# A change to a kernel

A Trainium2 kernel in Tile. Each change is traced through the code before it is run; then its result is given, and at the end why.

## The inputs

From the reference program:

~~~python
kernel_name = 'mk_recurrent_d1_jaxref_r4_19e06c'
def setup_inputs(seed: int=0):
    np.random.seed(seed)
    _w = jnp.asarray
    def _L0_attn_setup():
        import jax, jax.numpy as jnp
        import numpy as np
        EMBED_DIM = 256
        NUM_HEADS = 16
        CONTEXT = 250
        MAX_PERIOD = 10000.0
        HEAD_DIM = EMBED_DIM // NUM_HEADS
        def _apply_rope(q, k):
            B, H, T, D = q.shape
            ds = jnp.arange(D // 2, dtype=jnp.float32)
            freqs = jnp.exp(ds * (-np.log(MAX_PERIOD) * 2.0 / D))
            ts = jnp.arange(T, dtype=jnp.float32)
            ang = ts[:, None] * freqs[None, :]
            cos = jnp.cos(ang)
            sin = jnp.sin(ang)
            def rot(x):
                xr = x.reshape(B, H, T, D // 2, 2)
                xa, xb = (xr[..., 0], xr[..., 1])
                ya = xa * cos - xb * sin
                yb = xa * sin + xb * cos
                return jnp.stack([ya, yb], axis=-1).reshape(B, H, T, D)
            return (rot(q), rot(k))
        key = jax.random.key(seed)
        k1, k2, k3 = jax.random.split(key, 3)
        B, T = (2, 512)
        query = jax.random.normal(k1, (B, T, EMBED_DIM), jnp.float32)
        in_proj_w = jax.random.normal(k2, (3 * EMBED_DIM, EMBED_DIM), jnp.float32) * EMBED_DIM ** (-0.5)
        out_proj_w = jax.random.normal(k3, (EMBED_DIM, EMBED_DIM), jnp.float32) * EMBED_DIM ** (-0.5)
        return {'query': query, 'in_proj_w': in_proj_w, 'out_proj_w': out_proj_w}
    _L0_attn_in = _L0_attn_setup()
    def _L0_ffn_setup():
        import jax, jax.numpy as jnp
        import numpy as np
        import math
        D_IN = 256
        FEATURES = (1024, 1024, 256)
        BATCH, SEQ = (8, 512)
        def _conn_dense(kernel_bool, x):
            w = jnp.where(kernel_bool, jnp.float32(1.0), jnp.float32(-1.0))
            return x @ w
        key = jax.random.key(seed)
        kx, kk0, kk1, kk2 = jax.random.split(key, 4)
        x = jax.random.normal(kx, (BATCH, SEQ, D_IN), dtype=jnp.float32)
        k0 = jax.random.randint(kk0, (2 * D_IN, FEATURES[0]), 0, 2).astype(jnp.bool_)
        k1 = jax.random.randint(kk1, (FEATURES[0], FEATURES[1]), 0, 2).astype(jnp.bool_)
        k2 = jax.random.randint(kk2, (FEATURES[1], FEATURES[2]), 0, 2).astype(jnp.bool_)
        s0 = jnp.asarray(1.0 / math.sqrt(2 * D_IN), dtype=jnp.float32)
        s1 = jnp.asarray(1.0 / math.sqrt(FEATURES[0]), dtype=jnp.float32)
        s2 = jnp.asarray(1.0 / math.sqrt(FEATURES[1]), dtype=jnp.float32)
        return {'x': x, 'k0': k0, 'k1': k1, 'k2': k2, 's0': s0, 's1': s1, 's2': s2}
    _L0_ffn_in = _L0_ffn_setup()
    _d = {'L0_attn_query': _L0_attn_in['query'], 'L0_attn_in_proj_w': _L0_attn_in['in_proj_w'], 'L0_attn_out_proj_w': _L0_attn_in['out_proj_w'], 'L0_ffn_k0': _L0_ffn_in['k0'], 'L0_ffn_k1': _L0_ffn_in['k1'], 'L0_ffn_k2': _L0_ffn_in['k2'], 'L0_ffn_s0': _L0_ffn_in['s0'], 'L0_ffn_s1': _L0_ffn_in['s1'], 'L0_ffn_s2': _L0_ffn_in['s2']}
    _x0 = _d['L0_attn_query']
    _d['L0_attn_query'] = jax.random.normal(jax.random.fold_in(jax.random.key(seed), 1), (8, 512, 256), dtype=_x0.dtype)
    del _x0
    return _d
~~~

## The kernel

This version passes the check below.

~~~python
import heapq
import itertools
from contextlib import ExitStack
import concourse.bass as bass
import concourse.tile as tile
from concourse import mybir
from concourse.bass import ds, ts
from concourse.masks import make_identity
from concourse._compat import with_exitstack
F32 = mybir.dt.float32
F32R = mybir.dt.float32r
F16 = mybir.dt.float16
U8 = mybir.dt.uint8
AF = mybir.ActivationFunctionType
ALU = mybir.AluOpType
HEADS = 16
CONTEXT = 250
MAX_PERIOD = 10000.0
EPS = 1e-5
MASKED = -1e30
LEAST, MOST = 1e-20, 1e30
LEAST_VAR = 1e-11
X_SCALE, W1_SCALE = 2.0 ** 7, 2.0 ** -10
@with_exitstack
def tile_attention_times_gated_ffn(
    ctx: ExitStack,
    tc: tile.TileContext,
    x: bass.AP,
    x_t: bass.AP,
    w_qkv: bass.AP,
    w_o: bass.AP,
    k0: bass.AP,
    k1: bass.AP,
    k2: bass.AP,
    s: bass.AP,
    rope: bass.AP,
    out_t: bass.AP,
):
    nc = tc.nc
    P = 128
    B, T, E = x.shape
    H = HEADS
    D = E // H
    NT = T // P
    EC = E // P
    F0, F1 = k0.shape[1], k1.shape[1]
    NF0, NF1 = F0 // P, F1 // P
    SEEN = (CONTEXT + P) // 2 * 2
    WIN = 3 * P
    NG = H // 4
    assert CONTEXT <= 2 * P and D == 16 and EC == 2 and NT == 4 and NG == 4
    const = ctx.enter_context(tc.tile_pool(name="const", bufs=1))
    xpool = ctx.enter_context(tc.tile_pool(name="xpool", bufs=1))
    one = ctx.enter_context(tc.tile_pool(name="one", bufs=1))
    stacks = ctx.enter_context(tc.tile_pool(name="stacks", bufs=2))
    turned = ctx.enter_context(tc.tile_pool(name="turned", bufs=1))
    work = ctx.enter_context(tc.tile_pool(name="work", bufs=2))
    small = ctx.enter_context(tc.tile_pool(name="small", bufs=4))
    hpool = ctx.enter_context(tc.tile_pool(name="hpool", bufs=1))
    probs = ctx.enter_context(tc.tile_pool(name="probs", bufs=2))
    dram = ctx.enter_context(tc.tile_pool(name="dram", bufs=2, space=bass.MemoryType.DRAM))
    PSUM = bass.MemoryType.PSUM
    ps_s = ctx.enter_context(tc.tile_pool(name="ps_s", bufs=2, space=PSUM))
    ps_o = ctx.enter_context(tc.tile_pool(name="ps_o", bufs=1, space=PSUM))
    ps_m = ctx.enter_context(tc.tile_pool(name="ps_m", bufs=3, space=PSUM))
    xs = {}
    def load_x(b, t):
        xs[b, t] = xpool.tile([P, E], F32, tag=f"x{t}", name=f"x_{b}_{t}")
        queue = nc.scalar if b == 0 and t >= NT // 2 else nc.sync
        queue.dma_start(xs[b, t], x[b, ts(t, P), :])
    raw = ctx.enter_context(ExitStack())
    raw_pool = raw.enter_context(tc.tile_pool(name="raw", bufs=1))
    s_sb = const.tile([P, 5], F32, name="s_sb")
    first_half, second_half = s_sb[:, 3:4], s_sb[:, 4:5]
    wqkv_sb = const.tile([P, EC, 3 * E], F32, name="wqkv_sb")
    wo_sb = const.tile([P, EC, E], F32, name="wo_sb")
    rope_sb = const.tile([P, 2, T], F32, name="rope_sb")
    kb0 = raw_pool.tile([P, 2 * EC, F0], U8, name="kb0")
    kb1 = raw_pool.tile([P, NF0, F1], U8, name="kb1")
    kb2 = raw_pool.tile([P, NF1, E], U8, name="kb2")
    for t in range(NT):
        load_x(0, t)
    nc.scalar.dma_start(s_sb, s)
    for n in (1, 0, 2):
        nc.scalar.dma_start(
            wqkv_sb[:, :, ts(n, E)], w_qkv[:, ts(n, E)].rearrange("(c p) f -> p c f", p=P)
        )
    nc.sync.dma_start(kb0, k0.rearrange("(c p) f -> p c f", p=P))
    nc.sync.dma_start(rope_sb, rope.rearrange("i p t -> p i t"))
    nc.scalar.dma_start(kb1, k1.rearrange("(c p) f -> p c f", p=P))
    nc.sync.dma_start(kb2, k2.rearrange("(c p) f -> p c f", p=P))
    nc.sync.dma_start(wo_sb, w_o.rearrange("(c p) f -> p c f", p=P))
    ident = const.tile([P, P], F32, name="ident")
    make_identity(nc, ident)
    ones = const.tile([P, NT], F32, name="ones")
    nc.gpsimd.memset(ones, 1.0)
    minus_half = const.tile([P, NT], F32, name="minus_half")
    nc.gpsimd.memset(minus_half, -0.5)
    v_pad = const.tile([P, NT, H // 2, 3, D], F32, name="v_pad")
    nc.gpsimd.memset(v_pad, 1.0)
    counts = const.tile([P, 3 * B], F32, name="counts")
    moments = const.tile([P, 2, 32], F32, name="moments")
    nc.gpsimd.memset(moments, 0.0)
    w0, w1, w2 = (
        {
            p: const.tile(shape, dt, name=f"w{i}{p}_sb")
            for p, dt in (("h", F16), ("l", F32R))
        }
        for i, shape in enumerate(([P, EC, F0], [P, NF0, F1], [P, NF1, E]))
    )
    sgn = const.tile([P, 3], F32, name="sgn")
    sgnx = const.tile([P, 1], F32, name="sgnx")
    sgn2 = const.tile([P, 3], F32, name="sgn2")
    sgnn = const.tile([P, 3], F32, name="sgnn")
    scales = const.tile([P, 2], F32, name="scales")
    def signs():
        nc.vector.tensor_scalar(sgn2, s_sb[:, 0:3], 0.0, None, ALU.is_gt)
        nc.vector.tensor_scalar(sgnn, s_sb[:, 0:3], 0.0, None, ALU.is_lt)
        nc.vector.tensor_tensor(sgn, sgn2, sgnn, ALU.subtract)
        nc.vector.tensor_scalar(sgnx, sgn[:, 0:1], X_SCALE, None, ALU.mult)
        nc.vector.tensor_scalar(sgn2, sgn, 2.0 * W1_SCALE, None, ALU.mult)
        nc.vector.tensor_scalar(sgnn, sgn, -W1_SCALE, None, ALU.mult)
    def make_w0h(c):
        nc.vector.tensor_tensor(w0["h"][:, c], kb0[:, c], kb0[:, EC + c], ALU.subtract)
    def make_w0l(c):
        nc.scalar.copy(w0["l"][:, c], w0["h"][:, c])
    def make_w1(f, p, engine):
        w, k = w1[p][:, :, ts(f, P)], kb1[:, :, ts(f, P)]
        if engine is nc.scalar:
            nc.scalar.activation(w, k, AF.Identity, bias=sgnn[:, 1:2], scale=sgn2[:, 1:2])
        else:
            engine.tensor_scalar(w, k, sgn2[:, 1:2], sgnn[:, 1:2], ALU.mult, ALU.add)
    def make_w2():
        for p in "hl":
            nc.gpsimd.tensor_scalar(w2[p], kb2, 2.0, -1.0, ALU.mult, ALU.add)
        mag = small.tile([P, 3], F32, tag="mag", name="mag")
        nc.vector.tensor_tensor(mag, s_sb[:, 0:3], sgn, ALU.mult)
        nc.vector.tensor_scalar(
            mag[:, 0:1], mag[:, 0:1], 8.0 / (X_SCALE * W1_SCALE), mag[:, 1:2],
            ALU.mult, ALU.mult,
        )
        nc.vector.tensor_tensor(scales[:, 0:1], mag[:, 0:1], s_sb[:, 2:3], ALU.mult)
        nc.vector.tensor_scalar(scales[:, 1:2], scales[:, 0:1], -1.0, None, ALU.mult)
    SEQ = 42.0
    L1, L2, L3 = 0.87, 3.45, 1.87
    states = {}
    quick = set()
    def warm(count_):
        pw = ps_o.tile([P, P], F32, tag="po", name="warm")
        for n in range(count_):
            nc.tensor.matmul(pw, ident, ident, start=(n == 0), stop=(n == count_ - 1))
    def run(pieces):
        clock, count_, due = 0.0, itertools.count(), []
        def follow(at, more):
            for delay, f in more if isinstance(more, list) else ():
                heapq.heappush(due, (at + delay, next(count_), f))
        for _, cost, f in sorted(pieces, key=lambda piece: piece[0]):
            while due and due[0][0] <= clock:
                at, _, g = heapq.heappop(due)
                follow(at, g())
            more = f()
            clock += cost
            follow(clock, more)
        while due:
            at, _, g = heapq.heappop(due)
            follow(at, g())
    def stats(b):
        st = states[b] = {}
        n = 2 if b == 0 else NT
        mv = st["mv"] = moments[:, b % 2, : 3 * NT].rearrange("p (i t) -> p t i", t=NT)
        for t in range(NT):
            bn = small.tile([P, 6], F32, tag="bn", name=f"bn_{b}_{t}")
            nc.vector.bn_stats(bn, xs[b, t])
            nc.vector.bn_aggr(mv[:, t, 1:3], bn)
            if (t + 1) % n == 0:
                part = mv[:, t + 1 - n : t + 1, 0]
                nc.vector.tensor_scalar(part, mv[:, t + 1 - n : t + 1, 2], EPS, None, ALU.add)
                nc.gpsimd.tensor_tensor(part, part, minus_half[:, :n], ALU.pow)
        if b > 0:
            enough(b)
    def enough(b):
        mv = states[b]["mv"]
        nc.vector.scalar_tensor_tensor(
            mv[:, :, 2], mv[:, :, 2], LEAST_VAR, ones, ALU.is_ge, ALU.mult,
            accum_out=counts[:, 2 * B + b : 2 * B + b + 1],
        )
    raw_xT = {}
    def load_xT(b):
        raw_xT[b] = one.tile([P, EC, T], F32, tag="xT", name=f"xT_{b}")
        nc.sync.dma_start(raw_xT[b], x_t[b].rearrange("(c p) t -> p c t", p=P))
    def lay_down(b):
        turned_ = small.tile([P, 32], F32, tag="turned", name=f"moments_{b}")
        nc.vector.transpose(turned_, moments[:, b % 2])
        d = states[b]["moments"] = dram.tile([2 * NT, P], F32, tag="moments", name=f"d_{b}")
        for q in range(P // 32):
            nc.sync.dma_start(d[:, ts(q, 32)], turned_[32 * q : 32 * q + 2 * NT, :])
    def lay_over(b):
        st = states[b]
        of_all = st["of_all"] = turned.tile(
            [P, 2, T], F32, tag="mb", name=f"of_all_{b}", bufs=1
        )
        d = st["moments"].rearrange("(i t) p -> i (t p)", i=2)
        nc.sync.dma_start(of_all, d.partition_broadcast(P))
    def norm_turned(b, c):
        st = states[b]
        if c == 0:
            st["xT"] = raw_xT.pop(b)
            for p, dt in (("h", F16), ("l", F32R)):
                st["x" + p] = one.tile([P, EC, T], dt, tag="x" + p, name=f"x{p}_{b}")
        xT = st["xT"][:, c]
        for i, op in ((1, ALU.subtract), (0, ALU.mult)):
            nc.vector.tensor_tensor(xT, xT, st["of_all"][:, i], op)
        hi, lo = (st["x" + p][:, c] for p in "hl")
        def low():
            nc.vector.scalar_tensor_tensor(lo, xT, sgnx, hi, ALU.mult, ALU.subtract)
        return [(0.8, lambda: nc.scalar.mul(hi, xT, sgnx)), (1.3, low)]
    def norm(b, t):
        mv, xn = states[b]["mv"], xs[b, t]
        nc.vector.tensor_scalar(
            xn, xn, mv[:, t, 1:2], mv[:, t, 0:1], ALU.subtract, ALU.mult
        )
    def turn_x(b, t, plain=False):
        st = states[b]
        xn = xs.pop((b, t))
        if t == 0:
            st["xT"] = one.tile([P, EC, T], F32, tag="xT", name=f"xT_{b}")
            if plain:
                st["xp"] = one.tile([P, EC, T], F32, tag="xl", name=f"xp_{b}")
            else:
                for p, dt in (("h", F16), ("l", F32R)):
                    st["x" + p] = one.tile([P, EC, T], dt, tag="x" + p, name=f"x{p}_{b}")
        if not plain and t < 2:
            pt = ps_s.tile([P, 2, T], F32, tag="sc", name=f"xnT_ps_{b}_{t}")
            pt = pt[:, 0, : EC * P].rearrange("p (c q) -> p c q", c=EC)
        else:
            pt = ps_m.tile([P, EC, P], F32, tag="mm", name=f"xnT_ps_{b}_{t}")
        for c in range(EC):
            nc.tensor.transpose(pt[:, c, :], xn[:, ts(c, P)], ident)
        if plain:
            nc.vector.tensor_copy(st["xT"][:, :, ts(t, P)], pt)
            nc.scalar.mul(st["xp"][:, :, ts(t, P)], pt, sgnx)
            return
        hi, lo = (st["x" + p][:, :, ts(t, P)] for p in "hl")
        nc.scalar.copy(st["xT"][:, :, ts(t, P)], pt)
        st["parts", t] = [
            lambda: nc.scalar.mul(hi, pt, sgnx),
            lambda: nc.vector.scalar_tensor_tensor(lo, pt, sgnx, hi, ALU.mult, ALU.subtract),
        ]
        if t + 1 == NT:
            first_parts(2, 3)
    def first_parts(*tiles):
        for t in tiles:
            for f in states[0].pop(("parts", t)):
                f()
    def project_v(b, t):
        st = states[b]
        v = ps_m.tile([P, H // 2, 2, D], F32, tag="mm", name=f"v_ps_{b}_{t}")
        for c in range(EC):
            nc.tensor.matmul(
                v.rearrange("p n s d -> p (n s d)"),
                st["xT"][:, c, ts(t, P)],
                wqkv_sb[:, c, 2 * E :],
                start=(c == 0),
                stop=(c == EC - 1),
            )
        return [(0.0, lambda: nc.scalar.copy(v_pad[:, t, :, 0:3:2, :], v))]
    def project(b, what, part):
        st = states[b]
        col = E * "qk".index(what) + P * "ab".index(part)
        if b == 0 and what == "q":
            ps = ps_s.tile([P, 2, T], F32, tag="sc", name=f"{what}{part}_ps_{b}")[:, 0]
        else:
            ps = ps_m.tile([P, T], F32, tag="mm", name=f"{what}{part}_ps_{b}")
        for c in range(EC):
            nc.tensor.matmul(
                ps, wqkv_sb[:, c, ds(col, P)], st["xT"][:, c, :],
                start=(c == 0), stop=(c == EC - 1),
            )
        m = turned.tile(
            [P, 2, T], F32, tag=f"m{part}", name=f"m_{what}{part}_{b}",
            bufs=2 if part == "a" else 1,
        )
        st[what, part] = m
        hi_after, lo_after = (4.0, 5.1) if b else (7, 8.2) if what == "k" else (6, 7.2)
        def times(i):
            nc.vector.tensor_tensor(
                m[:, i], ps, rope_sb[:, i if part == "a" else 1 - i], ALU.mult
            )
        def both():
            times(0)
            times(1)
            if part == "b":
                return [
                    (1.4, lambda: rotate(b, what)),
                    (hi_after, lambda: split_hi(b, what)),
                    (lo_after, lambda: split_lo(b, what)),
                ]
        return [(1.5 if b == 0 and what + part == "qb" else 0.0, both)]
    def rotate(b, what):
        st = states[b]
        m, n = st[what, "a"], st.pop((what, "b"))
        for i, op in enumerate((ALU.subtract, ALU.add)):
            nc.gpsimd.tensor_tensor(m[:, i], m[:, i], n[:, i], op)
    def to_dram(b, what, part, tile_):
        st = states[b]
        for turn in range(2 if what == "q" else 1):
            if part == 0:
                st["dram", what, turn] = dram.tile(
                    [P, 4, T], F32, tag=f"{what}{turn}", name=f"d{what}{turn}_{b}"
                )
            nc.sync.dma_start(
                st["dram", what, turn][:, ds(2 * (part ^ turn), 2), :], tile_.bitcast(F32)
            )
    def split_hi(b, what):
        st = states[b]
        hi = st["hi"] = turned.tile([P, 2, T], F32R, tag="hi", name=f"{what}h_{b}")
        nc.scalar.copy(hi, st[what, "a"])
        to_dram(b, what, 0, hi)
    def split_lo(b, what):
        st = states[b]
        m = st.pop((what, "a"))
        lo = m.bitcast(F32R)
        nc.vector.tensor_tensor(lo, m, st["hi"].bitcast(F32), ALU.subtract)
        to_dram(b, what, 1, lo)
    def stack(b, g):
        st = states[b]
        for what in ("k0", "q0", "q1"):
            t = stacks.tile([P, T], F32R, tag=what, name=f"{what}_{b}_{g}")
            rows = st["dram", what[0], int(what[1])][32 * g : 32 * g + 32]
            nc.sync.dma_start(t.bitcast(F32), rows.rearrange("p n t -> (p n) t"))
            st[what, g] = t
    def prepare(b, plain=False):
        if b == 0 or plain:
            at = dict(stats=-40, norm=-38, x=-36, k=0, q=3, v=9.2)
            dp, dv = 1.5, 1.5
        else:
            at = dict(load=6, stats=9, down=10.5, over=12, norm=16.8, k=21.8, q=24.8, v=SEQ + 0.6)
            if b == 1:
                at.update(load=14.8, stats=12, down=17, over=18.8, norm=23, k=27, q=29)
            dp, dv = 1.5, 1.0
            at = {n: SEQ * (b - 1) + f for n, f in at.items()}
        out = [(at["stats"], 0, lambda: stats(b))]
        if "over" in at:
            out += [
                (at["load"], 0, lambda: load_xT(b)), (at["down"], 0, lambda: lay_down(b)),
                (at["over"], 0, lambda: lay_over(b)),
                (at["norm"], 0, lambda: norm_turned(b, 0)),
                (at["norm"] + 1.2, 0, lambda: norm_turned(b, 1)),
            ]
        for t in range(NT):
            if "over" not in at:
                out += [
                    (at["norm"] + t, 0, lambda t=t: norm(b, t)),
                    (at["x"] + t, 0.25, lambda t=t: turn_x(b, t, plain)),
                ]
            out.append((at["v"] + dv * t, 0.87, lambda t=t: project_v(b, t)))
        for what in "kq":
            out += [
                (at[what], 1.75, lambda w=what: project(b, w, "a")),
                (at[what] + dp, 1.75, lambda w=what: project(b, w, "b")),
            ]
        return out
    def layer(b, name, src, w, f, part=0, parts_=1, cols=slice(0, T)):
        st = states[b]
        nc_in = w["l"].shape[1]
        if f == 0 and part == 0 and cols.start == 0:
            for p, dt in (("h", F16), ("l", F32R)):
                st[name + p] = hpool.tile(
                    [P, NF0, T], dt, tag=f"{name}{p}", name=f"{name}{p}_{b}"
                )
        if part == 0:
            st["h"] = ps_m.tile([P, T], F32, tag="mm", name=f"h_ps_{b}_{f}")
        ph = st["h"][:, cols]
        of_both = [(p, c) for p in "hl" for c in range(nc_in)]
        n = len(of_both)
        for k in range(n * part // parts_, n * (part + 1) // parts_):
            p, c = of_both[k]
            nc.tensor.matmul(
                ph, w[p][:, c, ts(f, P)], st[src + p][:, c, cols],
                start=(k == 0), stop=(k == n - 1),
            )
        if part + 1 < parts_:
            return
        hi, lo = (st[name + p][:, f, cols] for p in "hl")
        def low():
            nc.vector.scalar_tensor_tensor(lo, ph, 0.0, hi, ALU.max, ALU.subtract)
        high = lambda: nc.scalar.activation(hi, ph, AF.Relu)
        return [(0.0, high), (0.6 if f + 1 < NF0 else 0.0, low)]
    def outputs(b):
        n = 1 if b + 1 < B else 2
        return [(f, ts(half, T // n)) for half in range(n) for f in range(EC)]
    def beside(b, u, tag):
        st = states[b]
        if b + 1 == B and u % 2:
            return st[tag][:, T // 2 :]
        if b + 1 == B and u == 2 and tag == "xr":
            st[tag] = turned.tile([P, 2, T], F32, tag="mb", name=f"xr_{b}_{u}", bufs=1)[:, 0]
        else:
            st[tag] = work.tile([P, T], F32, tag=tag, name=f"{tag}_{b}_{u}", bufs=1)
        return st[tag][:, : T // 2] if b + 1 == B else st[tag]
    def residual(b, u):
        f, cols = outputs(b)[u]
        xr = states[b]["xr", u] = beside(b, u, "xr")
        nc.sync.dma_start(xr, x_t[b, ts(f, P), cols])
    def last(b, u, how):
        st = states[b]
        f, cols = outputs(b)[u]
        if how == "final":
            pz = ps_s.tile([P, 2, T], F32, tag="sc", name=f"z_ps_{b}_{u}")[:, 0, : T // 2]
        else:
            pz = ps_m.tile([P, T], F32, tag="mm", name=f"z_ps_{b}_{u}")
            if b + 1 == B:
                pz = pz[:, : T // 2]
        if how == "at once":
            for c in range(NF1):
                nc.tensor.matmul(
                    pz, w2["l"][:, c, ts(f, P)].bitcast(F32), st["h2p"][:, c, cols],
                    start=(c == 0), stop=(c == NF1 - 1),
                )
        else:
            for p in "hl":
                for c in range(NF1):
                    nc.tensor.matmul(
                        pz, w2[p][:, c, ts(f, P)], st["h2" + p][:, c, cols],
                        start=(c == 0 and p == "h"), stop=(c == NF1 - 1 and p == "l"),
                    )
        if cols.start == 0:
            st["gate of", f] = outs.tile([P, T], F32, tag=f"gate{f}", name=f"gate_{b}_{f}")
        gate = st["gate", u] = st["gate of", f][:, cols]
        if how == "final":
            residual(b, u)
            den = beside(b, u, "den")
            def ends():
                nc.scalar.activation(den, pz, AF.Exp, scale=scales[:, 1:2])
                nc.scalar.activation(den, den, AF.Identity, bias=1.0)
                return [(0.0 if u == 2 else 0.88, ready)]
            def ready():
                nc.vector.reciprocal(den, den)
                nc.vector.scalar_tensor_tensor(
                    gate, pz, scales[:, 0:1], den, ALU.mult, ALU.mult
                )
            return [(0.0, ends)]
        def scale():
            nc.vector.tensor_scalar(gate, pz, scales[:, 0:1], None, ALU.mult)
            if how != "later":
                return [(7.5 if u == 0 else 11.0, lambda: gate_ready(b, u))]
        return [(0.0, scale)]
    def plain_ffn(b):
        st = states[b]
        for name, src, w in (("h1p", "xp", w0["l"]), ("h2p", "h1p", w1["l"])):
            h = st[name] = hpool.tile(
                [P, NF0, T], F32, tag=name[:2] + "l", name=f"{name}_{b}"
            )
            n = w.shape[1]
            for f in range(NF0):
                ps = ps_m.tile([P, T], F32, tag="mm", name=f"f_h_{b}_{f}")
                for c in range(n):
                    nc.tensor.matmul(
                        ps, w[:, c, ts(f, P)].bitcast(F32), st[src][:, c, :],
                        start=(c == 0), stop=(c == n - 1),
                    )
                nc.scalar.activation(h[:, f], ps, AF.Relu)
    def gate_ready(b, u):
        st = states[b]
        residual(b, u)
        gate, den = st["gate", u], beside(b, u, "den")
        nc.scalar.activation(den, gate, AF.Exp, scale=-1.0)
        width = T // 2 if b + 1 == B else T
        def add():
            nc.gpsimd.tensor_scalar(den, den, 1.0, None, ALU.add)
            return [(0.9 + 1.1 * k, lambda k=k: invert_(k)) for k in range(2)]
        def invert_(k):
            part = den[:, ts(k, width // 2)]
            nc.vector.reciprocal(part, part)
            if k == 1:
                return [(1.8, lambda: nc.gpsimd.tensor_tensor(gate, gate, den, ALU.mult))]
        return [(0.5, add)]
    HALF = NF1 * L2 / 2 + 2 * L3
    def last_at(b, u):
        if b + 1 < B:
            return SEQ * (b + 1) + 4 * L1 * (u + 1) + 2 * L3 * u
        return SEQ * b + NF0 * L1 + NT * L3 + HALF * (u // 2 + 1) - 2 * L3 + L3 * (u % 2)
    def late(b, u):
        if b + 1 == B:
            return last_at(b, 3) + L3 + 0.9 * u
        return SEQ * (b + 1) + (33.5 + 6.4 * u if b + 2 < B else 19.2 + 5.0 * u)
    def finish_ffn(b, u, how):
        quick.add(last_at(b, u))
        out = [(last_at(b, u), L3 * (2 if b + 1 < B else 1), lambda: last(b, u, how))]
        if how == "later":
            out.append((late(b, u) - 4.5, 0, lambda: gate_ready(b, u)))
        return out
    def ffn(b):
        now = SEQ * b + (NT * L3 if b == 0 else 0)
        out = []
        for f in range(NF0):
            quick.add(now)
            out.append((now, L1, lambda f=f: layer(b, "h1", "x", w0, f)))
            now += L1
            if f % 4 == 3 and b > 0:
                now += 2 * L3
        if b + 1 == B:
            for half in range(2):
                cols = ts(half, T // 2)
                for f in range(NF1):
                    quick.add(now)
                    out.append((
                        now, L2 / 2,
                        lambda f=f, cols=cols: layer(b, "h2", "h1", w1, f, cols=cols),
                    ))
                    now += L2 / 2
                now += 2 * L3
            return out
        for f in range(NF1):
            quick.add(now)
            for i in range(2):
                out.append(
                    (now, L2 / 2, lambda f=f, i=i: layer(b, "h2", "h1", w1, f, i, 2))
                )
                now += L2 / 2
        return out
    seen = [min(SEEN, T - j * P) for j in range(NT)]
    assert seen == [378, 378, 256, 128]
    cut = T - seen[0]
    whole_0, whole_1, whole_2, whole_3 = ((j, 0, n) for j, n in enumerate(seen))
    left_1, right_1 = (1, 0, cut), (1, cut, seen[1] - cut)
    steps = [
        [(0, *whole_0), (0, *left_1)],
        [(0, *right_1), (0, *whole_2)],
        [(0, *whole_3), (1, *whole_0)],
        [(1, *whole_1), (1, *whole_3)],
        [(1, *whole_2), (2, *whole_2)],
        [(2, *whole_0), (2, *left_1)],
        [(2, *right_1), (2, *whole_3), (3, *whole_3)],
        [(3, *whole_0), (3, *left_1)],
        [(3, *right_1), (3, *whole_2)],
    ]
    used = [[n for n, step_ in enumerate(steps) if g in {x[0] for x in step_}] for g in range(NG)]
    pending = []
    def once(f):
        calls = [f]
        return lambda: calls.pop()() if calls else None
    def scores(b, i):
        st = states[b]
        sc = [
            ps_s.tile([P, 2, T], F32, tag="sc", name=f"sc_{b}_{i}_{half}")
            for half in range(2)
        ]
        off = 0
        for g, j, first, n in steps[i]:
            for turn in range(2):
                for r in range(4):
                    row = slice(32 * r, 32 * r + 32)
                    nc.tensor.matmul(
                        sc[r // 2][:, r % 2, ds(off, n)],
                        st["k0", g][row, ts(j, P)],
                        st[f"q{turn}", g][row, ds(j * P + first, n)],
                        start=(turn == 0),
                        stop=(turn == 1),
                        skip_group_check=True,
                    )
            off += n
        return sc, off
    def exponentials(b, i, sc, n):
        p = probs.tile([P, 4, T], F32, tag="p", name=f"p_{b}_{i}")
        def exps():
            half_of(0)
            return [(0.3, second)]
        def half_of(half):
            nc.scalar.activation(
                p[:, 2 * half : 2 * half + 2, :n], sc[half][:, :, :n], AF.Exp,
                scale=D ** -0.5,
            )
        second = once(lambda: half_of(1) or [(0.6, masks)])
        masks = once(lambda: mask(i, p))
        return p, lambda: (second(), masks()), once(exps)
    def mask(i, p):
        off = 0
        for g, j, first, n in steps[i]:
            if first == 0:
                block = p[:, :, ds(off, P)]
                nc.gpsimd.affine_select(
                    out=block, in_=block, compare_op=ALU.is_ge, fill=0.0,
                    base=0, pattern=[[0, 4], [1, P]], channel_multiplier=-1,
                )
            beyond = first + n - CONTEXT
            if beyond > 0:
                block = p[:, :, ds(off + n - beyond, beyond)]
                nc.gpsimd.affine_select(
                    out=block, in_=block, compare_op=ALU.is_ge,
                    fill=0.0, base=-1, pattern=[[0, 4], [-1, beyond]],
                    channel_multiplier=1,
                )
            off += n
    def v_columns(j, g, r):
        of_pair = v_pad[:, j, 4 * (g // 2) + r].rearrange("p three d -> p (three d)")
        return of_pair[:, ds(D * (g % 2), 2 * D)]
    over = []
    def values(b, i, p):
        st = states[b]
        blocks, off = [], 0
        for g, j, first, n in steps[i]:
            blocks.append((g, j, first, n, p, off))
            off += n
        g = over[0][0] if over else blocks[0][0]
        assert over or i == 0 or st["group"] == g or blocks[0][1:3] == (0, 0)
        now = [x for x in over + blocks if x[0] == g]
        now.sort(key=lambda x: x[1:3] != (0, 0))
        over[:] = [x for x in blocks if x[0] != g]
        if now[0][1:3] == (0, 0):
            st["po"] = ps_o.tile([P, T], F32, tag="po", name=f"po_{b}_{g}")
            st["group"] = g
        po = st["po"]
        done = i >= used[g][-1]
        for k, (_, j, first, n, p_, off) in enumerate(now):
            for r in range(4):
                nc.tensor.matmul(
                    po[32 * r : 32 * r + 32, ds(j * P + first, n)],
                    v_columns(j, g, r),
                    p_[:, r, ds(off, n)],
                    start=(j == 0),
                    stop=(done and k == len(now) - 1),
                    skip_group_check=True,
                )
        if done:
            return [(0.0, lambda: keep(b, g, po))]
    def keep(b, g, po):
        st = states[b]
        if g % 2 == 0:
            for name, rows in (("V", first_half), ("S", second_half)):
                tile_ = st["half", name] = outs.tile(
                    [P, T], F32, tag=f"{name}{g // 2}", name=f"{name}_{b}_{g}",
                    bufs=2 if name == "V" else 1,
                )
                nc.scalar.mul(tile_, po, rows)
        else:
            for name, rows in (("V", second_half), ("S", first_half)):
                tile_ = st[name, g // 2] = st.pop(("half", name))
                nc.vector.scalar_tensor_tensor(tile_, po, rows, tile_, ALU.mult, ALU.add)
    def flush():
        if pending:
            *before, of_step = pending.pop()
            for f in before:
                f()
            return values(*of_step)
    def step(b, i):
        sc, n = scores(b, i)
        had = len(pending)
        more = flush() or []
        p, masks, exps = exponentials(b, i, sc, n)
        pending.append((exps, masks, (b, i, p)))
        return [(-0.7 if had else 0.0, exps)] + more
    def attention(b, among):
        first, end = SEQ * b + (20.6 if b == 0 else 0.0), ends_at(b)
        inside = sorted((at, cost) for at, cost, _ in among if first <= at < end)
        whole = sum(cost for _, cost in inside)
        times, done = [], 0.0
        places = {}
        for at, cost in inside:
            if at in quick or b == 0:
                places[at] = done
            done += cost
        for n in range(len(steps)):
            at = min(places, key=lambda at: abs(places[at] * len(steps) - whole * n))
            del places[at]
            times.append(at - 0.01)
        out = []
        for n in range(len(steps)):
            out.append((times[n], 1.7, lambda n=n: step(b, n)))
        for g in range(NG):
            at = times[used[g - 2][-1]] + 0.01 if g > 1 else first - (
                2.0 if b == 0 else 4.0 if b == 1 else 9.0
            )
            if b and g == 1:
                at = first + 0.01
            out.append((at, 0, lambda g=g: stack(b, g)))
        if b + 1 == B:
            out.append((end, 0.7, flush))
        return out
    def ends_at(b):
        return SEQ * b + (30.0 if b + 1 == B else SEQ)
    def invert(b, pair, n):
        part = states[b]["S", pair][:, ts(n, T // 4)]
        nc.vector.reciprocal(part, part)
    def divide(b, pair):
        st = states[b]
        V, S = st["V", pair], st["S", pair]
        R = turned.tile([P, 2, T], F32, tag="hi", name=f"R_{b}_{pair}")[:, 0]
        nc.vector.stream_shuffle(R, S, [(n + D) % 32 for n in range(32)])
        def product():
            nc.gpsimd.tensor_tensor(V, V, R, ALU.mult)
            return [(3.0 if b + 1 < B else 0.0, below)]
        def below():
            nc.gpsimd.tensor_scalar(R, S, 1 / MOST, None, ALU.is_ge)
            return [(4.0 if b + 1 < B else 1.5, count)]
        def count():
            n = 2 * b + pair
            nc.vector.scalar_tensor_tensor(
                R, S, 1 / LEAST, R, ALU.is_le, ALU.mult, accum_out=counts[:, n : n + 1]
            )
        return [(2.0, product)]
    def project_o(b, u, final=False):
        st = states[b]
        f, cols = outputs(b)[u]
        xr = st["xr", u]
        pp = ps_m.tile([P, T], F32, tag="mm", name=f"att_ps_{b}_{u}")
        if b + 1 == B:
            pp = pp[:, : T // 2]
        for c in range(EC):
            nc.tensor.matmul(
                pp, wo_sb[:, c, ts(f, P)], st["V", c][:, cols],
                start=(c == 0), stop=(c == EC - 1),
            )
        if final and u in (1, 2):
            if u == 1:
                st["att"] = turned.tile([P, 2, T], F32, tag="ma", name=f"att_{b}", bufs=2)
            att = st["att"][:, u - 1, : T // 2]
            def out_of_psum():
                y = st["gate", u]
                nc.scalar.copy(att, pp)
                nc.gpsimd.tensor_tensor(y, y, att, ALU.mult)
                adder = nc.vector if u == 1 else nc.gpsimd
                adder.tensor_tensor(y, y, xr, ALU.add)
                nc.sync.dma_start(out_t[b, ts(f, P), cols], y)
            return [(0.0, out_of_psum)]
        def product():
            y = st["gate", u]
            nc.vector.tensor_tensor(y, pp, y, ALU.mult)
            return [(0.0 if final else 0.5, store)]
        def store():
            y = st.pop(("gate", u))
            very_last = final and u + 1 == len(outputs(b))
            adder, queue = (nc.vector, nc.scalar) if very_last else (nc.gpsimd, nc.sync)
            adder.tensor_tensor(y, y, xr, ALU.add)
            queue.dma_start(out_t[b, ts(f, P), cols], y)
        return [(0.0, product)]
    def finish(b, final=False):
        out = []
        for u in range(len(outputs(b))):
            out.append((
                late(b, u), 1.75 if b + 1 < B else 0.87,
                lambda u=u: project_o(b, u, final),
            ))
        return out
    def divisions(b):
        out = []
        for pair in range(2):
            if b + 1 < B:
                first, d = (SEQ * b + 30.0, 2.0) if pair == 0 else (SEQ * (b + 1) + 4.2, 2.0)
            else:
                first, d = SEQ * b + (20.0 if pair == 0 else 30.6), 1.3
            for n in range(4):
                out.append((first + d * n, 0, lambda p=pair, n=n: invert(b, p, n)))
            out.append((first + d * 4, 0, lambda p=pair: divide(b, p)))
        return out
    whole = small.tile([1, 1], mybir.dt.int32, tag="whole", name="whole")
    def add_up():
        total = ps_m.tile([1, 3 * B], F32, tag="mm", name="total")
        nc.tensor.matmul(total, ones[:, 0:1], counts, start=True, stop=True)
        found_f = small.tile([1, 1], F32, tag="found", name="found_f")
        nc.vector.tensor_reduce(found_f, total, mybir.AxisListType.X, ALU.add)
        nc.vector.tensor_copy(whole, found_f)
    outs = None
    def swap():
        nonlocal outs
        raw.close()
        outs = ctx.enter_context(tc.tile_pool(name="outs", bufs=1))
    everything = [
        (-34.6, 0, signs), (-40.5, 0, lambda: warm(9)), (-34.7, 0, lambda: warm(2)),
        (-32.5, 0, lambda: warm(1)), (-31.0, 0, lambda: enough(0)),
        (-32.7, 0, lambda: first_parts(0, 1)),
        (19.2, 0, make_w2), (22.5, 0, swap), (SEQ * (B - 1) + 45.0, 0, add_up),
    ]
    for c in range(EC):
        everything += [
            (-34.4 if c == 0 else -32.8, 0, lambda c=c: make_w0h(c)),
            (-32.9 if c == 0 else -32.6, 0, lambda c=c: make_w0l(c)),
        ]
    for w, f, at, engine in (
        ("l", 0, -20, nc.gpsimd), ("l", 1, -19, nc.gpsimd), ("l", 2, 5.1, nc.gpsimd),
        ("h", 0, -17, nc.scalar), ("h", 1, -16, nc.scalar), ("h", 2, 5.2, nc.gpsimd),
        ("l", 3, 11.8, nc.gpsimd), ("l", 4, 11.9, nc.gpsimd), ("l", 5, 12.0, nc.gpsimd),
        ("l", 6, 19.3, nc.gpsimd), ("l", 7, 19.4, nc.gpsimd), ("h", 3, 15.2, nc.scalar),
        ("h", 4, 17.0, nc.scalar), ("h", 5, 18.7, nc.scalar), ("h", 6, 20.4, nc.scalar),
        ("h", 7, 22.2, nc.scalar),
    ):
        everything.append((at, 0, lambda f=f, w=w, e=engine: make_w1(f, w, e)))
    for b in range(B):
        everything += prepare(b) + ffn(b)
        for u in range(len(outputs(b))):
            how = "later" if b + 1 < B else "soon" if u < 2 else "final"
            everything += finish_ffn(b, u, how)
        for t in range(NT):
            if b + 1 < B:
                at = SEQ * b + 1.5 if b else 2.0
                everything.append((at + t, 0, lambda b=b, t=t: load_x(b + 1, t)))
        everything += divisions(b) + finish(b, b + 1 == B)
    for b in range(B):
        everything += attention(b, everything)
    ET = mybir.EngineType
    with tc.manual_schedule(engines={ET.PE, ET.DVE, ET.Activation, ET.Pool, ET.SP}):
        run(everything)
    n_rows = P * 2 * B * T + B * T
    found = nc.values_load(whole[0:1, 0:1], min_val=0, max_val=n_rows)
    def shifted(b, g, t, r, po):
        st = states[b]
        row = slice(32 * r, 32 * r + 32)
        j0 = max(0, t - 2)
        n = (t + 1 - j0) * P
        h = 4 * g + r
        sc = ps_s.tile([P, 2, T], F32, tag="sc", name=f"f_sc_{b}_{t}_{h}")
        for turn in range(2):
            nc.tensor.matmul(
                sc[:, 0, :n],
                st[f"q{turn}", g][row, ts(t, P)],
                st["k0", g][row, ds(j0 * P, n)],
                start=(turn == 0),
                stop=(turn == 1),
            )
        p = probs.tile([P, 4, WIN], F32, tag="p", name=f"f_p_{b}_{t}_{h}")
        x_, e, eT = p[:, 0, :n], p[:, 1, :n], p[:, 2, :]
        nc.scalar.copy(x_, sc[:, 0, :n])
        off = (t - j0) * P
        nc.gpsimd.affine_select(
            out=x_, in_=x_, compare_op=ALU.is_ge, fill=MASKED,
            base=off, pattern=[[-1, n]], channel_multiplier=1,
        )
        nc.gpsimd.affine_select(
            out=x_, in_=x_, compare_op=ALU.is_ge, fill=MASKED,
            base=CONTEXT - 1 - off, pattern=[[1, n]], channel_multiplier=-1,
        )
        top = small.tile([P, 1], F32, tag="top", name=f"f_top_{b}_{t}_{h}")
        nc.vector.tensor_reduce(top, x_, mybir.AxisListType.X, ALU.max)
        nc.vector.tensor_scalar(x_, x_, top, None, ALU.subtract)
        nc.scalar.activation(e, x_, AF.Exp, scale=D ** -0.5)
        pt = ps_s.tile([P, 2, T], F32, tag="sc", name=f"f_pt_{b}_{t}_{h}")
        for j in range(n // P):
            nc.tensor.transpose(pt[:, 0, ts(j, P)], e[:, ts(j, P)], ident)
        nc.scalar.copy(eT[:, :n], pt[:, 0, :n])
        for j in range(n // P):
            nc.tensor.matmul(
                po[32 * r : 32 * r + 32, ts(t, P)],
                v_columns(j0 + j, g, r),
                eT[:, ts(j, P)],
                start=(j == 0),
                stop=(j == n // P - 1),
            )
    with tc.If(found < n_rows):
        for b in range(B):
            for t in range(NT):
                load_x(b, t)
            run(prepare(b, plain=True))
            plain_ffn(b)
            for u in range(len(outputs(b))):
                run(finish_ffn(b, u, "at once"))
            for g in range(NG):
                stack(b, g)
                po = ps_o.tile([P, T], F32, tag="po", name=f"f_po_{b}_{g}")
                for t in range(NT):
                    for r in range(4):
                        shifted(b, g, t, r, po)
                keep(b, g, po)
            run(divisions(b))
            run(finish(b))
def _rope(t, d):
    import numpy as np
    i = np.arange(d // 2, dtype=np.float32)
    freqs = np.exp(i * np.float32(-np.log(MAX_PERIOD) * 2.0 / d)).astype(np.float32)
    ang = np.arange(t, dtype=np.float32)[:, None] * freqs[None, :]
    both = np.stack([np.cos(ang).T, np.sin(ang).T])
    return np.tile(both, (1, HEADS, 1)).astype(np.float32)
def kernel(**inputs):
    import numpy as np
    import concourse.bacc as bacc
    from concourse.bass_utils import run_bass_kernel_spmd
    given = {k: np.asarray(v) for k, v in inputs.items()}
    x = given["L0_attn_query"]
    B, T, E = x.shape
    D = E // HEADS
    pairs = np.arange(E).reshape(HEADS, D // 2, 2).transpose(2, 0, 1).reshape(-1)
    by_place = np.arange(E).reshape(2, 2, 4, D).transpose(0, 2, 1, 3).reshape(-1)
    order = np.concatenate([pairs, E + pairs, 2 * E + by_place])
    scales = [given[f"L0_ffn_s{i}"].reshape(()) for i in range(3)]
    s = np.tile(np.array(scales + [0, 0], np.float32), (128, 1))
    s[:, 3] = np.arange(128) % 32 < D
    s[:, 4] = 1 - s[:, 3]
    laid_out = {
        "x": x,
        "x_t": x.transpose(0, 2, 1),
        "w_qkv": given["L0_attn_in_proj_w"][order].T,
        "w_o": given["L0_attn_out_proj_w"].T[by_place],
        "k0": given["L0_ffn_k0"],
        "k1": given["L0_ffn_k1"],
        "k2": given["L0_ffn_k2"],
        "s": s,
        "rope": _rope(T, D),
    }
    nc = bacc.Bacc(
        "TRN2", target_bir_lowering=False, num_devices=1, dynamic_dma_scratch_size=1024
    )
    arrays, args = {}, []
    for name, a in laid_out.items():
        a = np.ascontiguousarray(a)
        arrays[f"in_{name}_dram"] = a
        args.append(
            nc.dram_tensor(
                f"in_{name}_dram", a.shape, mybir.dt.from_np(a.dtype), kind="ExternalInput"
            ).ap()
        )
    args.append(nc.dram_tensor("out_dram", (B, E, T), F32, kind="ExternalOutput").ap())
    with tile.TileContext(nc) as tc:
        tile_attention_times_gated_ffn(tc, *args)
    r = run_bass_kernel_spmd(nc, [arrays], core_ids=[0])
    return np.ascontiguousarray(r.results[0]["out_dram"].transpose(0, 2, 1))
~~~

## The check

Each version is built for the chip and then run in the instruction-level simulator with its race detector on. The run must end, and the outputs must be finite and agree with the reference within bounds. A version can fail by a data race, a semaphore race, a deadlock, NaN or inf, wrong values, a read of memory that it has not written, or a refusal by the build. The simulator fills memory that was never written with NaN and refuses most reads of bytes that still belong to an earlier tile. Tile gives a tile its slot at its first write; tiles of one tag take their slots in the order in which the code first writes them, while other ready work may be reordered; a deadlock over slots is found when the kernel is built.

## Change 1, to the kernel above

~~~diff
--- before.py
+++ after.py
@@ -229,7 +229,10 @@
             else:
                 for p, dt in (("h", F16), ("l", F32R)):
                     st["x" + p] = one.tile([P, EC, T], dt, tag="x" + p, name=f"x{p}_{b}")
-        if not plain and t < 2:
+        if not plain and t == 2:
+            pt = ps_o.tile([P, T], F32, tag="po", name=f"xnT_ps_{b}_{t}")
+            pt = pt[:, : EC * P].rearrange("p (c q) -> p c q", c=EC)
+        elif not plain and t < 2:
             pt = ps_s.tile([P, 2, T], F32, tag="sc", name=f"xnT_ps_{b}_{t}")
             pt = pt[:, 0, : EC * P].rearrange("p (c q) -> p c q", c=EC)
         else:
@@ -247,14 +250,18 @@
             lambda: nc.vector.scalar_tensor_tensor(lo, pt, sgnx, hi, ALU.mult, ALU.subtract),
         ]
         if t + 1 == NT:
-            first_parts(2, 3)
+            first_parts(0, 1)
     def first_parts(*tiles):
         for t in tiles:
             for f in states[0].pop(("parts", t)):
                 f()
     def project_v(b, t):
         st = states[b]
-        v = ps_m.tile([P, H // 2, 2, D], F32, tag="mm", name=f"v_ps_{b}_{t}")
+        if b == 0:
+            v = ps_s.tile([P, 2, T], F32, tag="sc", name=f"v_ps_{b}_{t}")[:, 0, :E]
+            v = v.rearrange("p (n s d) -> p n s d", s=2, d=D)
+        else:
+            v = ps_m.tile([P, H // 2, 2, D], F32, tag="mm", name=f"v_ps_{b}_{t}")
         for c in range(EC):
             nc.tensor.matmul(
                 v.rearrange("p n s d -> p (n s d)"),
@@ -264,24 +271,30 @@
                 stop=(c == EC - 1),
             )
         return [(0.0, lambda: nc.scalar.copy(v_pad[:, t, :, 0:3:2, :], v))]
-    def project(b, what, part):
+    def project(b, what, part, half=None):
         st = states[b]
         col = E * "qk".index(what) + P * "ab".index(part)
         if b == 0 and what == "q":
             ps = ps_s.tile([P, 2, T], F32, tag="sc", name=f"{what}{part}_ps_{b}")[:, 0]
+        elif half == 1:
+            ps = st.pop(part)
         else:
             ps = ps_m.tile([P, T], F32, tag="mm", name=f"{what}{part}_ps_{b}")
-        for c in range(EC):
-            nc.tensor.matmul(
-                ps, wqkv_sb[:, c, ds(col, P)], st["xT"][:, c, :],
-                start=(c == 0), stop=(c == EC - 1),
-            )
+            st[part] = ps
+        for cols in [slice(0, T)] if half is None else [ts(half, T // 2)]:
+            for c in range(EC):
+                nc.tensor.matmul(
+                    ps[:, cols], wqkv_sb[:, c, ds(col, P)], st["xT"][:, c, cols],
+                    start=(c == 0), stop=(c == EC - 1),
+                )
+        if half == 0:
+            return
         m = turned.tile(
             [P, 2, T], F32, tag=f"m{part}", name=f"m_{what}{part}_{b}",
             bufs=2 if part == "a" else 1,
         )
         st[what, part] = m
-        hi_after, lo_after = (4.0, 5.1) if b else (7, 8.2) if what == "k" else (6, 7.2)
+        hi_after, lo_after = (4.0, 5.1) if b else (4.5, 5.7) if what == "k" else (5, 6.2)
         def times(i):
             nc.vector.tensor_tensor(
                 m[:, i], ps, rope_sb[:, i if part == "a" else 1 - i], ALU.mult
@@ -334,10 +347,10 @@
             at = dict(stats=-40, norm=-38, x=-36, k=0, q=3, v=9.2)
             dp, dv = 1.5, 1.5
         else:
-            at = dict(load=6, stats=9, down=10.5, over=12, norm=16.8, k=21.8, q=24.8, v=SEQ + 0.6)
+            at = dict(load=9, stats=9, down=10.5, over=12, norm=16.8, k=21.8, q=24.8, v=SEQ + 6.36)
             if b == 1:
-                at.update(load=14.8, stats=12, down=17, over=18.8, norm=23, k=27, q=29)
-            dp, dv = 1.5, 1.0
+                at.update(load=18.65, stats=15, down=18, over=18.7, norm=24.8, k=26.6, q=28.4)
+            dp, dv = 1.5, 0.01
             at = {n: SEQ * (b - 1) + f for n, f in at.items()}
         out = [(at["stats"], 0, lambda: stats(b))]
         if "over" in at:
@@ -353,12 +366,19 @@
                     (at["norm"] + t, 0, lambda t=t: norm(b, t)),
                     (at["x"] + t, 0.25, lambda t=t: turn_x(b, t, plain)),
                 ]
-            out.append((at["v"] + dv * t, 0.87, lambda t=t: project_v(b, t)))
+            when = at["v"] + (dv * t if b == 0 or plain or t + 1 < NT else 0.94)
+            out.append((when, 0.87, lambda t=t: project_v(b, t)))
         for what in "kq":
-            out += [
-                (at[what], 1.75, lambda w=what: project(b, w, "a")),
-                (at[what] + dp, 1.75, lambda w=what: project(b, w, "b")),
-            ]
+            for n, part in enumerate("ab"):
+                if b == 0 and what == "k" and not plain:
+                    out += [
+                        (-34.3 if n == 0 else -32.95, 0.87, lambda p=part: project(b, "k", p, 0)),
+                        (at["k"] + dp * n, 0.87, lambda p=part: project(b, "k", p, 1)),
+                    ]
+                else:
+                    out.append((
+                        at[what] + dp * n, 1.75, lambda w=what, p=part: project(b, w, p),
+                    ))
         return out
     def layer(b, name, src, w, f, part=0, parts_=1, cols=slice(0, T)):
         st = states[b]
@@ -478,12 +498,12 @@
     HALF = NF1 * L2 / 2 + 2 * L3
     def last_at(b, u):
         if b + 1 < B:
-            return SEQ * (b + 1) + 4 * L1 * (u + 1) + 2 * L3 * u
+            return SEQ * (b + 1) + (2 + 4 * u) * L1 + 2 * L3 * u
         return SEQ * b + NF0 * L1 + NT * L3 + HALF * (u // 2 + 1) - 2 * L3 + L3 * (u % 2)
     def late(b, u):
         if b + 1 == B:
             return last_at(b, 3) + L3 + 0.9 * u
-        return SEQ * (b + 1) + (33.5 + 6.4 * u if b + 2 < B else 19.2 + 5.0 * u)
+        return SEQ * (b + 1) + (33.5 + 6.4 * u if b + 2 < B else 20.5 + 5.0 * u)
     def finish_ffn(b, u, how):
         quick.add(last_at(b, u))
         out = [(last_at(b, u), L3 * (2 if b + 1 < B else 1), lambda: last(b, u, how))]
@@ -497,7 +517,7 @@
             quick.add(now)
             out.append((now, L1, lambda f=f: layer(b, "h1", "x", w0, f)))
             now += L1
-            if f % 4 == 3 and b > 0:
+            if f % 4 == 1 and b > 0:
                 now += 2 * L3
         if b + 1 == B:
             for half in range(2):
@@ -637,16 +657,18 @@
             for name, rows in (("V", second_half), ("S", first_half)):
                 tile_ = st[name, g // 2] = st.pop(("half", name))
                 nc.vector.scalar_tensor_tensor(tile_, po, rows, tile_, ALU.mult, ALU.add)
-    def flush():
-        if pending:
-            *before, of_step = pending.pop()
+    def flush(leave=0):
+        out = []
+        while len(pending) > leave:
+            *before, of_step = pending.pop(0)
             for f in before:
                 f()
-            return values(*of_step)
+            out += values(*of_step) or []
+        return out
     def step(b, i):
         sc, n = scores(b, i)
         had = len(pending)
-        more = flush() or []
+        more = flush(leave=1 if i < 2 else 0)
         p, masks, exps = exponentials(b, i, sc, n)
         pending.append((exps, masks, (b, i, p)))
         return [(-0.7 if had else 0.0, exps)] + more
@@ -669,7 +691,7 @@
             out.append((times[n], 1.7, lambda n=n: step(b, n)))
         for g in range(NG):
             at = times[used[g - 2][-1]] + 0.01 if g > 1 else first - (
-                2.0 if b == 0 else 4.0 if b == 1 else 9.0
+                3.5 if b == 0 else 4.0 if b == 1 else 9.0
             )
             if b and g == 1:
                 at = first + 0.01
@@ -678,7 +700,7 @@
             out.append((end, 0.7, flush))
         return out
     def ends_at(b):
-        return SEQ * b + (30.0 if b + 1 == B else SEQ)
+        return SEQ * b + (33.0 if b + 1 == B else SEQ)
     def invert(b, pair, n):
         part = states[b]["S", pair][:, ts(n, T // 4)]
         nc.vector.reciprocal(part, part)
@@ -746,9 +768,9 @@
         out = []
         for pair in range(2):
             if b + 1 < B:
-                first, d = (SEQ * b + 30.0, 2.0) if pair == 0 else (SEQ * (b + 1) + 4.2, 2.0)
+                first, d = (SEQ * b + 30.0, 2.0) if pair == 0 else (SEQ * (b + 1) + 6.5, 2.0)
             else:
-                first, d = SEQ * b + (20.0 if pair == 0 else 30.6), 1.3
+                first, d = SEQ * b + (22.5 if pair == 0 else 33.6), 1.3
             for n in range(4):
                 out.append((first + d * n, 0, lambda p=pair, n=n: invert(b, p, n)))
             out.append((first + d * 4, 0, lambda p=pair: divide(b, p)))
@@ -766,10 +788,10 @@
         raw.close()
         outs = ctx.enter_context(tc.tile_pool(name="outs", bufs=1))
     everything = [
-        (-34.6, 0, signs), (-40.5, 0, lambda: warm(9)), (-34.7, 0, lambda: warm(2)),
-        (-32.5, 0, lambda: warm(1)), (-31.0, 0, lambda: enough(0)),
-        (-32.7, 0, lambda: first_parts(0, 1)),
-        (19.2, 0, make_w2), (22.5, 0, swap), (SEQ * (B - 1) + 45.0, 0, add_up),
+        (-34.6, 0, signs), (-40.5, 0, lambda: warm(9)), (-34.7, 0, lambda: warm(0)),
+        (-31.0, 0, lambda: enough(0)),
+        (-32.7, 0, lambda: first_parts(2, 3)),
+        (19.2, 0, make_w2), (22.5, 0, swap), (SEQ * (B - 1) + 47.6, 0, add_up),
     ]
     for c in range(EC):
         everything += [
~~~

### Trace

1. The hunks in diff order.
 - `turn_x`: tile t == 2 of the first layer moves to `ps_o` tag "po". `first_parts(0, 1)` now runs at t == 3.
 - `project_v`: layer 0 moves to `ps_s` tag "sc".
 - `project`: gains `half`, a key `st[part]`, sliced columns and shorter split delays.
 - `prepare`: moves load, stats and v times, and splits layer 0's k projections in two.
 - `last_at`, `late`, `ffn`: the gaps move from f%4==3 to f%4==1.
 - `flush(leave)` and `step`: two steps may be pending.
 - stack, `ends_at`, divisions and `add_up` are retimed.
 - `warm(2)` becomes `warm(0)`, `warm(1)` goes, and `first_parts(2, 3)` runs at -32.7.

2. Does the opening fit its PSUM slots? PE order is T0 (-36) and T1 (-35) in the two "sc" slots, k-a half 0 (-34.3) in "mm", T2 (-34) in "po", T3 (-33) in "mm", and k-b half 0 (-32.95) in "mm". That is three "mm" tiles in three slots. The next "mm" tile is `layer` at 7.48, after `first_parts(2, 3)` and both k reads. "po" holds `warm(9)`, then T2, and no attention tile before step 0. Each `st["parts", t]` is set before its pop, and `signs` at -34.6 writes `sgnx` first.

3. Does k half 0 read unwritten `xT`? It reads columns 0:256, which `nc.scalar.copy(st["xT"][:, :, ts(t, P)], pt)` wrote for t = 0 and 1. Half 1 at 0 and 1.5 reads 256:512, written by t = 2 and 3.
 Half 1's `start` clears the bits of the whole bank. The Trainium skill's PSUM page says that only bits are cleared, not data, and half 0 already ended with stop. Its sums stay.

4. Keys: `st[part] = ps` is set at half 0, and `ps = st.pop(part)` takes it at half 1. Layer 0's q takes the `ps_s` branch and does not touch the key. In the plain path `half` is None, so nothing is popped.

5. Does the shared `st["hi"]` survive the shorter delays? The clock after k-b is 1.0 + 1.74 + 1.74 = 4.48, so k's split runs at 8.98 and 10.18. The q pieces end at 7.98, `both` is due at 9.48, and the split at 14.48 and 15.68. k's low part precedes q's high part. Stack 0 has at = 17.1, when the clock is about 21.9, so both DRAM parts are written before the read.

6. Layer 0's v in "sc": v0 comes at 9.2, after two h1 pieces have moved the clock to 9.72, past the due 9.48 of qb's `both`. Each v has an immediate copy. In the plain path v1 may be issued before qb's `both`, but that DVE work depends only on qb, the rope and a rotated "mb" tile, so there is no cycle. The slice `[:, 0, :E]` is contiguous, 256 fp32, within one bank.

7. The delicate place is `v_pad`, one buffer for all layers. With `leave=1` at i < 2, step 0 of layer b leaves (b-1, 8) pending, step 1 flushes it, and step 2 flushes (b, 0) and (b, 1). Do the new v copies fall between these?
 For b = 1..6 the window's costs are 7.48 + 6.96 + 27.6 + 3.48 + 7 + 3.5 = 56.02, a ninth being 6.22. Prefixes at quick places are 0 at 0, 0.87 at 0.87, 1.74 at 1.74, 5.48 at 5.48, 6.35 at 6.35, 9.83 at 7.22, 11.57 at 8.09 and 12.44 at 8.96.
 Step 1 aims at 6.22 and lands at 6.34. Step 2 aims at 12.45 and lands at 8.95. The v pieces are at 6.36, 6.37, 6.38 and 7.30, so the old values are read first and the new ones written before use.

8. The last layer has another grid. Its window to 33.0 costs 40.69, a ninth being 4.52. Step 1 lands at 5.47. Step 2 aims at 9.04 and takes the place at 7.22, so 7.21, before v3 at 7.30. Does it read v3?
 It flushes `[(0, *whole_0), (0, *left_1)]` and `[(0, *right_1), (0, *whole_2)]`, blocks 0 to 2 only. v0 to v2 are copied by then. Block 3 first occurs in step 2's own values, flushed at step 3 (8.95). The suspicion does not hold.

9. Two pending steps against "p" with two slots: at step 1 `flush` issues values(b-1, 8) before the exponentials of (b, 1). At step 2 both older steps are flushed before the new p. PE order is scores, then old values, so the slot chain has no cycle. The pop is `pop(0)`, so `over`, `st["group"]` and "po" see the steps in order. `values(...) or []` covers None.

10. Is `keep` traced before the divisions?
 - Pair 1 of layer b starts at 6.5 in the next window, and its keep follows step 1 at 6.34 or 5.47.
 - Pair 0 needs step 5. In layer 0 the window costs 27.7, and step 5 lands at 29.955. The piece at 29.965 pops keep before 30.0.
 - In the last layer step 5 is at 19.6 against 22.5.
 - The final flush at 33.0 precedes 33.6.
 - `add_up` at 47.6 comes well after the last count, due 3.5 clock units after 38.8.

11. Single slots elsewhere:
 - `load_xT(b+1)` at 9 follows v3 at 7.30, the last read of `xT`.
 - For layer 1 the load at 18.65 follows v at 13.7.
 - "mb" goes `of_all_1` (18.7), norms (24.8, 26.0), then k's part b at 28.1.
 - `S1` of layer 6 is counted within 9 clock units of 14.5, before keep(7, 2) at 24.78, by which about 13.8 have passed.
 - Layer 6's gate chain needs 4.3 units from 16.0, and about 6.9 pass before `project_o` at 20.5.
 - Stacks at first - 9 follow step 6 at 28.23, whose scores are the last reader of that slot.

12. `warm(0)` calls `tile()` and writes nothing. A slot is given at the first write, so it takes none. Whether the builder objects to an untouched tile is not shown by the printed lines.

13. No fault was found. The riskiest access is the `v_pad` overwrite under the deferred flush. It is closed by `leave=1 if i < 2 else 0` together with v at 6.36 and its last tile at 7.30, between steps 1 and the first use. What remains is the empty tile of `warm(0)` and the tight hand placement. The forecast is a pass.

Verdict before the run: it passes the check (chance of passing: 85 in 100).

### Result

The version passed the check. It also gave the right result on a Trainium2 chip.

## Why change 1 passed

A near version read memory that it had not written, or went out of bounds:

~~~text
RuntimeError: Attempt to read data for sbuf tensor counts_131 (id: 21) accessed memory that's partially uninitialized
~~~

From that version to this one:

~~~diff
--- before.py
+++ after.py
@@ -348,8 +348,8 @@
             dp, dv = 1.5, 1.5
         else:
-            at = dict(load=10, stats=9, down=10.5, over=12, norm=16.8, k=21.8, q=24.8, v=SEQ + 5.2)
+            at = dict(load=9, stats=9, down=10.5, over=12, norm=16.8, k=21.8, q=24.8, v=SEQ + 6.36)
             if b == 1:
                 at.update(load=18.65, stats=15, down=18, over=18.7, norm=24.8, k=26.6, q=28.4)
-            dp, dv = 1.5, 1.0
+            dp, dv = 1.5, 0.01
             at = {n: SEQ * (b - 1) + f for n, f in at.items()}
         out = [(at["stats"], 0, lambda: stats(b))]
@@ -367,5 +367,6 @@
                     (at["x"] + t, 0.25, lambda t=t: turn_x(b, t, plain)),
                 ]
-            out.append((at["v"] + dv * t, 0.87, lambda t=t: project_v(b, t)))
+            when = at["v"] + (dv * t if b == 0 or plain or t + 1 < NT else 0.94)
+            out.append((when, 0.87, lambda t=t: project_v(b, t)))
         for what in "kq":
             for n, part in enumerate("ab"):
@@ -498,5 +499,5 @@
     def last_at(b, u):
         if b + 1 < B:
-            return SEQ * (b + 1) + 4 * L1 * (u + 1) + 2 * L3 * u
+            return SEQ * (b + 1) + (2 + 4 * u) * L1 + 2 * L3 * u
         return SEQ * b + NF0 * L1 + NT * L3 + HALF * (u // 2 + 1) - 2 * L3 + L3 * (u % 2)
     def late(b, u):
@@ -517,5 +518,5 @@
             out.append((now, L1, lambda f=f: layer(b, "h1", "x", w0, f)))
             now += L1
-            if f % 4 == 3 and b > 0:
+            if f % 4 == 1 and b > 0:
                 now += 2 * L3
         if b + 1 == B:
@@ -700,5 +701,5 @@
         return out
     def ends_at(b):
-        return SEQ * b + (36.0 if b + 1 == B else SEQ)
+        return SEQ * b + (33.0 if b + 1 == B else SEQ)
     def invert(b, pair, n):
         part = states[b]["S", pair][:, ts(n, T // 4)]
@@ -770,5 +771,5 @@
                 first, d = (SEQ * b + 30.0, 2.0) if pair == 0 else (SEQ * (b + 1) + 6.5, 2.0)
             else:
-                first, d = SEQ * b + (24 if pair == 0 else 36.6), 1.3
+                first, d = SEQ * b + (22.5 if pair == 0 else 33.6), 1.3
             for n in range(4):
                 out.append((first + d * n, 0, lambda p=pair, n=n: invert(b, p, n)))
@@ -791,5 +792,5 @@
         (-31.0, 0, lambda: enough(0)),
         (-32.7, 0, lambda: first_parts(2, 3)),
-        (19.2, 0, make_w2), (22.5, 0, swap), (SEQ * (B - 1) + 45.0, 0, add_up),
+        (19.2, 0, make_w2), (22.5, 0, swap), (SEQ * (B - 1) + 47.6, 0, add_up),
     ]
     for c in range(EC):
~~~

It could most easily have broken at `add_up`, whose matmul reads all of `counts`. `run` sorts pieces by their listed time, but while pieces remain a delayed call is issued only when `due[0][0] <= clock`, and the clock sums the costs.

The last `count` is due 2.0 + 0.0 + 1.5 = 3.5 cost units after `divide(7, 1)`. That rule comes from the code.

In this version `divide` stands at 33.6 + 4 × 1.3 = 38.8 and `add_up` at 47.6. Between them lie four half-width h2 pieces (38.88, 40.605, 42.33, 44.055; 6.9 units) and `last(7, 2)` at 45.78 (1.87). That makes 8.77, so `count` is issued first.

In the near version `first` was 36.6, `divide` stood at 41.8 and `add_up` at 45.0. Only the pieces at 42.33 and 44.055 lay between: 3.45 units, 0.05 short of 3.5. So `add_up` was issued before `count` had written column 2·7 + 1 = 15. The message names `counts_131` as "partially uninitialized"; the column is likely, from this count.

The kernel before the change had `divide` at 35.8 and `add_up` at 45.0, with five such pieces, 8.625 units.

The trace in hindsight. Step 10 decided it: "`add_up` at 47.6 comes well after the last count, due 3.5 clock units after 38.8". It names the right pair and the right delay, but it does not add up the costs between them. Those are 8.77 units, so the claim holds. Step 12 left a doubt about the untouched tile of `warm(0)`; the result settles that the build accepts it. The hand placement called tight in step 13 held in the simulator, and the chip run gave the right result.

To carry over. When a list scheduler issues delayed calls by accumulated cost but sorts pieces by listed time, sum the costs between a delayed write's parent and the piece that reads it, whenever either time is moved.
